# A change to a kernel

A Trainium2 kernel in Tile. Each change is traced through the code before it is run; then its result is given, and at the end why.

## The inputs

The reference program's inputs, by name, type and shape:

~~~text
L0_attn_x: float32 [2, 1024, 256]
L0_attn_Wq: float32 [256, 256]
L0_attn_Wk: float32 [256, 256]
L0_attn_Wv: float32 [256, 256]
L0_attn_Wp: float32 [256, 256]
L0_attn_bp: float32 [256]
L0_ffn_W_fc: float32 [1024, 256]
L0_ffn_W_proj: float32 [256, 1024]
L1_attn_wq_a: float32 [192, 256]
L1_attn_q_a_ln_w: float32 [192]
L1_attn_wq_b: float32 [3072, 192]
L1_attn_wkv_a: float32 [128, 256]
L1_attn_kv_a_ln_w: float32 [64]
L1_attn_wkv_b: float32 [4096, 64]
L1_attn_wo: float32 [256, 2048]
L1_ffn_w1: float32 [704, 256]
L1_ffn_w2: float32 [704, 256]
L1_ffn_w3: float32 [256, 704]
~~~

## The kernel

This version passes the check below. Parts that the changes do not touch are left out, as marked.

~~~python
from contextlib import ExitStack
import concourse.bass as bass
import concourse.tile as tile
from concourse import mybir
from concourse._compat import with_exitstack
from concourse.masks import make_identity
F32 = mybir.dt.float32
BF16 = mybir.dt.bfloat16
AF = mybir.ActivationFunctionType
ALU = mybir.AluOpType
AX = mybir.AxisListType
P = 128
B, S, E = 2, 1024, 256
NT = B * S // P
TB = S // P
KC = E // P
SC = 512
H0, D0 = 16, 16
HID0 = 1024
NH, NOPE, ROPE, VH = 16, 128, 64, 128
LQ, LKV = 192, 64
R2 = LQ - P
NPAIR = NH // 2
# ... lines 24 to 26 left out
QK_SCALE = (NOPE + ROPE) ** -0.5
MASKED = -3.0e38
@with_exitstack
def two_layers(ctx: ExitStack, tc: tile.TileContext, a: dict, out: bass.AP):
# ... lines 31 to 33 left out
    const = ctx.enter_context(tc.tile_pool(name="const", bufs=1))
    small = ctx.enter_context(tc.tile_pool(name="small", bufs=8))
    main = ctx.enter_context(tc.tile_pool(name="main", bufs=1))
    dram1 = ctx.enter_context(tc.tile_pool(name="dram1", bufs=1, space=bass.MemoryType.DRAM))
    x1 = dram1.tile([B * S, E], F32, tag="x1", name="x1")
    x1_d = x1.rearrange("(n p) e -> p n e", p=P)
    x_sb = main.tile([P, NT, E], F32, tag="x", name="x_sb")
    EVEN_ODD = [slice(b * TB + k, (b + 1) * TB, 2) for b in range(B) for k in range(2)]
    def load_x(b):
        for at in EVEN_ODD[2 * b : 2 * b + 2]:
            nc.sync.dma_start(x_sb[:, at, :], x_d[:, at, :])
    load_x(0)
    ident = const.tile([P, P], F32, tag="ident", name="ident")
    make_identity(nc, ident)
    maskz = const.tile([P, SC], BF16, tag="maskz", name="maskz")
# ... lines 49 to 53 left out
    ones = const.tile([P, P], F32, tag="ones", name="ones")
    nc.gpsimd.memset(ones, 1.0)
    eps = {}
    for key, v in (("ln", 1e-5), ("rms0", 1.1920929e-07), ("rms1", 1e-6)):
        eps[key] = const.tile([P, 1], F32, tag=f"eps_{key}", name=f"eps_{key}")
        nc.gpsimd.memset(eps[key], v)
    nc.scalar.activation(small.tile([P, 1], F32, tag="root", name="root"), eps["ln"], AF.Sqrt)
    turn = [0]
    def copy_out(dst, src, scale=None):
        turn[0] += 1
        if turn[0] % 2:
            if scale is None:
                nc.vector.tensor_copy(dst, src)
            else:
                nc.vector.tensor_scalar(dst, src, scale, None, ALU.mult)
        else:
            nc.scalar.activation(dst, src, AF.Copy, scale=1.0 if scale is None else scale)
    QP = NPAIR // 2
    steps = [(b, i, g) for b in range(B) for i in range(TB - 1, TB // 2 - 1, -1) for g in range(2)]
    ready = {}
    def ahead(n):
        b, i, g = steps[n]
        pool = att if n % 2 else main
        qc = pool.tile([P, 2, 2 * QP * P], F32, tag="qc", name="qc").rearrange(
            "p k (h r t) -> p k h r t", h=2, r=QP
        )
        known = (b, i) == steps[0][:2]
        ready[b, i, g] = [
            Query(b, t, g, k if known else None, qc[:, k]) for k, t in enumerate((i, TB - 1 - i))
        ]
        return ready[b, i, g]
    class Query:
        def __init__(self, b, i, g, at, qc):
            self.b, self.i, self.g = b, i, g
            if at is not None:
                self.trig = trig[:, 2 * at], trig[:, 2 * at + 1]
            else:
                self.trig = tuple(
                    att.tile([P, P], F32, tag=key, name=key, bufs=2) for key in ("cosq", "sinq")
                )
                for t, key in zip(self.trig, ("cosq", "sinq")):
                    nc.sync.dma_start(t, a[key][:, i * P : (i + 1) * P])
            self.qc = qc
        def project(self, t):
            b, g = self.b, self.g
            tok = slice(self.i * P, (self.i + 1) * P)
            self.pe, self.lat = t[:, 0], t[:, 1]
            for r in range(QP):
                for dst, lo in ((self.pe, 0), (self.lat, R2)):
                    nc.tensor.matmul(
                        dst[:, r * P : (r + 1) * P], folded["w2"][lo : lo + R2, QP * g + r, :],
                        qnT[b][lo : lo + R2, 1, tok], start=(r == 0), stop=False,
                        tile_position=(lo, 0), skip_group_check=True,
                    )
            for dst, w in ((self.pe, wpe), (self.lat, folded["wm"])):
                for r in range(QP):
                    nc.tensor.matmul(
                        dst[:, r * P : (r + 1) * P], w[:, QP * g + r, :], qnT[b][:, 0, tok],
                        start=False, stop=(r == QP - 1), skip_group_check=True,
                    )
        def latent(self):
            for hh in range(2):
                nc.scalar.copy(
                    self.qc[0:64, hh].rearrange("p r t -> p (r t)"),
                    self.lat[64 * hh : 64 * hh + 64],
                )
        def rotate(self, engines=(nc.gpsimd, nc.gpsimd, nc.gpsimd), room=None):
            one, even, odd = engines
            cos, sin = (t.unsqueeze(1).to_broadcast([P, QP, P]) for t in self.trig)
            t1, t2 = room or (
                att.tile([P, QP, P], F32, tag=key, name=key) for key in ("t1", "t2")
            )
            nc.scalar.copy(t1.rearrange("p r t -> p (r t)"), self.pe)
            self.latent()
            for lo, hi in ((0, 64), (64, 0)):
                nc.scalar.copy(t2[lo : lo + 64], t1[hi : hi + 64])
            one.tensor_tensor(t1, t1, cos, ALU.mult)
            one.tensor_tensor(t2, t2, sin, ALU.mult)
            for hh in range(2):
                for x in range(2):
                    at = 64 * x + 32 * hh
                    (even, odd)[x].tensor_tensor(
                        self.qc[64 + 32 * x : 96 + 32 * x, hh], t1[at : at + 32],
                        t2[at : at + 32], ALU.add,
                    )
    with ExitStack() as scope:
        l0 = scope.enter_context(tc.tile_pool(name="l0", bufs=1))
        l0t = scope.enter_context(tc.tile_pool(name="l0t", bufs=2))
        ps0 = scope.enter_context(tc.tile_pool(name="ps0", bufs=1, space=bass.MemoryType.PSUM))
        dram = scope.enter_context(tc.tile_pool(name="dram0", bufs=1, space=bass.MemoryType.DRAM))
        NG = 4 * B
        GC = 4 * D0
        def ps_pair():
            return ps0.tile([P, 2, SC], F32, tag="s", name="ps_s", bufs=2)
        def ps_bank():
            return ps0.tile([P, SC], F32, tag="m", name="ps_m", bufs=3)
        def keep_warm(n):
            pt = ps_bank()
            for k in range(n):
                nc.tensor.matmul(pt[:, :P], ones, ones, start=(k == 0), stop=(k == n - 1))
        def temp(name):
            return l0t.tile([P, SC], F32, tag="temp", name=name, bufs=6)
        wqkv = main.tile([P, 8 * E], F32, tag="wC", name="wqkv")
# ... lines 157 to 159 left out
        wfc = main.tile([P, KC, HID0], F32, tag="wA", name="wfc")
        wpr = main.tile([P, HID0 // P, E], F32, tag="wB", name="wpr")
        wp = l0.tile([P, KC, E], F32, tag="wp", name="wp")
        bp = l0.tile([P, E], F32, tag="bp", name="bp")
        def load_rest():
            for t, key in ((bp, "bp"), (wpr, "wpr"), (wp, "wp")):
                nc.sync.dma_start(t, a[key])
        half1 = l0.tile([P, P], BF16, tag="half1", name="half1")
# ... lines 168 to 170 left out
        both = l0.tile([P, 2, H0, GC], F32, tag="stage", name="stage")
# ... lines 172 to 174 left out
        both = main.tile([P, 2, TB, P], F32, tag="qc", name="nmx")
# ... lines 176 to 179 left out
        xnT = [main.tile([P, KC, S], F32, tag=f"xnT{b}", name=f"xnT0_{b}") for b in range(B)]
        mv = l0.tile([P, NT, 2], F32, tag="ln_mv", name="ln_mv")
        rstd = l0.tile([P, NT], F32, tag="ln_rstd", name="ln_rstd")
        def ln_stat(n):
            st = small.tile([P, 6], F32, tag="ln_st", name="ln_st")
            nc.vector.bn_stats(st, x_sb[:, n, :])
            nc.vector.bn_aggr(mv[:, n, :], st)
        def ln_root(at):
            nc.scalar.activation(rstd[:, at], mv[:, at, 1], AF.Sqrt, bias=eps["ln"])
        def ln_stats(at):
            for n in range(*at.indices(NT)):
                ln_stat(n)
            ln_root(at)
        def ln_rstd(at):
            nc.vector.reciprocal(rstd[:, at], rstd[:, at])
        def four(g):
            return slice(4 * g, 4 * g + 4)
        def ln_norm(n, step=1, engine=nc.vector, home=None):
            xn = temp("xn") if home else l0t.tile([P, SC], F32, tag="xn", name="xn", bufs=1)
            for k in range(2):
                t = n + k * step
                engine.tensor_scalar(
                    xn[:, k * E : (k + 1) * E], x_sb[:, t, :], mv[:, t, 0:1], rstd[:, t : t + 1],
                    ALU.subtract, ALU.mult,
                )
            return xn
        def ln_turn(xnT, n, xn, step=1):
            pt = ps_bank()
            for k in range(2):
                for kc in range(KC):
                    nc.tensor.transpose(
                        pt[:, (2 * kc + k) * P : (2 * kc + k + 1) * P],
                        xn[:, k * E + kc * P : k * E + (kc + 1) * P], ident,
                    )
            at = n % TB
            to = xnT[n // TB].rearrange("p c (n t) -> p c n t", t=P)[:, :, at : at + step + 1 : step, :]
            nc.scalar.copy(to, pt.rearrange("p (c n t) -> p c n t", c=KC, n=2))
        def ternary(w):
            t = {}
            def begin():
                t["ab"] = l0t.tile([P, SC], BF16, tag="q_ab", name="q_ab", bufs=1)
                nc.scalar.activation(t["ab"], w, AF.Abs)
                t["sg"] = l0t.tile([P, SC], BF16, tag="q_sg", name="q_sg", bufs=1)
                nc.scalar.activation(t["sg"], w, AF.Sign)
            def scale():
                tot = ps_bank()
                nc.tensor.matmul(tot, half1, t["ab"], start=True, stop=True)
                t["sc"] = l0t.tile([P, SC], BF16, tag="q_sc", name="q_sc", bufs=1)
                nc.vector.tensor_scalar(t["sc"], tot, 1.0 / 64, 1e-8, ALU.mult, ALU.max)
                nc.vector.tensor_tensor(t["sg"], t["sg"], t["sc"], ALU.mult)
            def choose():
                nc.vector.scalar_tensor_tensor(
                    t["ab"], t["sc"], 0.5 + 1.0 / 512, t["ab"], ALU.mult, ALU.is_lt
                )
            def put():
                th = temp("q_th")
                nc.vector.tensor_tensor(th, t["ab"], t["sg"], ALU.mult)
                nc.gpsimd.tensor_tensor(th, th, w, ALU.subtract)
                nc.gpsimd.tensor_tensor(w, w, th, ALU.add)
            return begin, scale, choose, put
        rows = {}
        def project(g, i, engine=nc.scalar):
            b, h4 = divmod(g, 4)
            pw = ps_bank()
            for m in range(2):
                for kc in range(KC):
                    nc.tensor.matmul(
                        pw[:, m * E : (m + 1) * E], wqkv[:, i, kc, m * P : (m + 1) * P],
                        xnT[b][:, kc, :].rearrange("p (c h t) -> p c h t", c=4, h=4)[:, :, h4, :],
                        start=(kc == 0), stop=(kc == KC - 1),
                    )
            proj = temp("proj")
            scale = 0.25 if i == 0 else 1.0
            if engine is nc.scalar:
                nc.scalar.activation(proj, pw, AF.Copy, scale=scale)
            else:
                nc.vector.tensor_scalar(proj, pw, scale, None, ALU.mult)
            rows[g, i] = dram.tile([2 * P, E], F32, tag=f"rows{g}{i}", name=f"rows{g}{i}")
            queue = nc.scalar if (g, i) == (0, 0) else nc.sync
            queue.dma_start(
                rows[g, i].rearrange("(m p) t -> p m t", p=P), proj.rearrange("p (m t) -> p m t", m=2)
            )
        heads, values = {}, {}
        def fetch(g, i):
            src = rows[g, i].rearrange("(j d) t -> d j t", d=D0)
            for c in range(4):
                nc.sync.dma_start(stage[i][32 * c : 32 * c + D0], src[:, :, GC * c : GC * (c + 1)])
        def permute(g, i):
            t = l0t.tile([P, S], F32, tag=f"head{i}", name=f"head{i}_{g}", bufs=1 if i == 2 else 3)
            to, fro = t.rearrange("p (t j) -> p t j", j=H0), stage[i].rearrange("p j t -> p t j")
            if g == 0 and i == 1:
                nc.vector.tensor_copy(to, fro)
            elif (g == 0 and i == 0) or (g == 1 and i == 1):
                nc.scalar.copy(to, fro)
            else:
                nc.gpsimd.tensor_copy(to, fro)
            heads[g, i] = t
        def gather(g, i):
            fetch(g, i)
            permute(g, i)
        def turn_values(g, half):
            if half == 0:
                values[g] = l0t.tile([P, TB, P], F32, tag="v", name=f"v_{g}")
            vT = heads[g, 2]
            pt = ps_bank()
            for j in range(4):
                nc.tensor.transpose(
                    pt[:, j * P : (j + 1) * P], vT[:, (4 * half + j) * P : (4 * half + j + 1) * P], ident
                )
            nc.scalar.copy(
                values[g][:, 4 * half : 4 * half + 4, :].rearrange("p j d -> p (j d)"), pt
            )
        def quad(t, c, rows=32):
            return t[32 * c : 32 * c + rows]
        MAXIMA = [(3, 0), (2, 0), (1, 0), (0, 0)] + [(i, 0) for i in range(4, 8)] + [
            (i, SC) for i in (7, 6, 5, 4)
        ]
        WEIGHTS = [(0, j) for j in range(4)] + [(1, j) for j in range(8)]
        WIDTH = [512, 384, 256, 128] + [512] * 4 + [512, 384, 256, 128]
        def maxima(g, n, pair):
            i, k0 = MAXIMA[n]
            w = WIDTH[n]
            k, q = heads[g, 1], heads[g, 0]
            tiles = []
            two = ps_pair() if g == 0 else None
            for c in pair:
                t = ps_bank() if g else two[:, c % 2, :]
                nc.tensor.matmul(
                    t[:, :w], quad(q, c, D0)[:, i * P : (i + 1) * P], quad(k, c, D0)[:, k0 : k0 + w],
                    start=True, stop=True, tile_position=(32 * c, 0),
                )
                tiles.append(t)
            def reduce():
                for c, t in zip(pair, tiles):
                    dst = nmx[g % 2][:, i, 32 * c + D0 : 32 * c + D0 + 1]
                    if k0 + w == (i + 1) * P:
                        junk = temp("junk")
                        nc.vector.tensor_tensor_reduce(
                            junk[:, :w], t[:, :w], maskz[:, SC - w :], -1.0, dst if k0 else 3.0e38,
                            ALU.add, ALU.min, dst,
                        )
                    else:
                        nc.vector.tensor_reduce(dst, t[:, :w], AX.X, ALU.max, negate=True)
            return reduce
        def finish(g, half):
            q = heads[g, 0][:, half * SC : (half + 1) * SC]
            pt = ps_bank()
            for i in range(4):
                nc.tensor.transpose(pt[:, i * P : (i + 1) * P], nmx[g % 2][:, 4 * half + i, :], ident)
            nc.vector.tensor_tensor(q, q, pt, ALU.add)
        held, box = {}, {}
        ctx_n = l0.tile([P, TB, E], F32, tag="ctx_n", name="ctx_n")
        def scores(g, n, pair):
            iq, j = WEIGHTS[n]
            k, q = heads[g, 1], heads[g, 0]
            w = WIDTH[n]
            at = (4 * iq + 4) * P - w
            if (g, n) not in held:
                held[g, n] = l0t.tile([P, 4, SC], F32, tag="p", name="p", bufs=3)
            p = held[g, n]
            t = ps_pair()
            for c in pair:
                nc.tensor.matmul(
                    t[:, c % 2, :w], quad(k, c, D0 + 1)[:, j * P : (j + 1) * P],
                    quad(q, c, D0 + 1)[:, at : at + w],
                    start=True, stop=True, tile_position=(32 * c, 0),
                )
            def weights():
                nc.scalar.activation(p[:, pair[0] : pair[0] + 2, :w], t[:, :, :w], AF.Exp)
                if j >= 4 * iq:
                    nc.gpsimd.affine_select(
                        out=p[:, pair[0] : pair[0] + 2, :P], in_=p[:, pair[0] : pair[0] + 2, :P],
                        compare_op=ALU.is_ge, fill=0.0, base=0,
                        pattern=[[0, 2], [1, P]], channel_multiplier=-1,
                    )
            return weights
        def product(g, n):
            iq, j = WEIGHTS[n]
            w = WIDTH[n]
            p = held[g, n]
            if j == 0:
                box["o"] = ps0.tile([P, SC], F32, tag="o", name="ps_o")
            for c in range(4):
                nc.tensor.matmul(
                    quad(box["o"], c)[:, SC - w :], values[g][:, j, 32 * c : 32 * c + 32], p[:, c, :w],
                    start=(j == 0), stop=(j == 4 * iq + 3), tile_position=(0, 32 * c),
                )
        def take(g, iq):
            box["oT", g, iq] = temp("oT")
            nc.scalar.copy(box["oT", g, iq], box["o"])
        def close(g, iq):
# ... lines 371 to 376 left out
            rinv = l0t.tile([P, 4, 4], F32, tag="rinv0", name="rinv0")
# ... lines 378 to 383 left out
        def project_out(b, i):
# ... lines 385 to 389 left out
            ctxT = l0t.tile([P, 2, P], F32, tag="ctxT", name="ctxT")
            nc.scalar.copy(ctxT.rearrange("p m t -> p (m t)"), pt[:, : 2 * P])
            def rest():
                po = ps_bank()
                for m in range(2):
                    nc.tensor.matmul(
                        po[:, :E], ctxT[:, m, :], wp[:, m, :], start=(m == 0), stop=(m == 1)
                    )
                xt = x_sb[:, b * TB + i, :]
                nc.vector.tensor_tensor(xt, xt, po[:, :E], ALU.add)
            return rest
        NH0 = HID0 // P
        def ffn(n):
            f = {}
            def up(hc):
                if hc == 0:
                    f["acc"] = l0t.tile([P, SC], F32, tag="acc", name="acc")
                if hc % 2 == 0:
                    f["h", hc // 2] = l0t.tile([P, 2, SC], F32, tag="four", name="hT", bufs=4)
# ... lines 409 to 419 left out
                if hc == 0:
                    nc.gpsimd.tensor_tensor(f["acc"], h, h, ALU.mult)
                else:
                    sq = temp("sq")
                    nc.scalar.activation(sq, h, AF.Square)
                    nc.gpsimd.tensor_tensor(f["acc"], f["acc"], sq, ALU.add)
            def stat():
                pr = ps_bank()
                for t in range(4):
                    nc.tensor.matmul(
                        pr[:, t : t + 1], f["acc"][:, t * P : (t + 1) * P], ones[:, 0:1],
                        start=True, stop=True,
                    )
                f["rn"] = small.tile([P, 4], F32, tag="rn", name="rn")
                nc.scalar.activation(f["rn"], pr[:, 0:4], AF.Sqrt, bias=eps["rms0"], scale=1.0 / HID0)
                nc.vector.reciprocal(f["rn"], f["rn"])
            def down(t, e):
                po = ps_bank()
                cols = slice(e * P, (e + 1) * P)
                for hc in range(NH0):
# ... lines 440 to 442 left out
                    )
                    if t + e == 0 and hc == 4:
                        stat()
                xt = x_sb[:, 4 * n + t, cols]
                nc.vector.scalar_tensor_tensor(
                    xt, po[:, :P], f["rn"][:, t : t + 1], xt, ALU.mult, ALU.add
                )
            return [lambda hc=hc: up(hc) for hc in range(NH0)] + [
# ... lines 451 to 458 left out
        ]:
            weight_steps.append(ternary(w))
        xnT1, w1t, st = [], {}, {}
        ssq = l0.tile([P, NT], F32, tag="ssq", name="ssq")
        ssk = l0.tile([P, NT], F32, tag="ssk", name="ssk")
        kT = main.tile([P, B * S], F32, tag="kT", name="kT")
        def load1(key):
            if key == "w1":
                w1t[key] = main.tile([P, 2048], F32, tag="wC", name=key)[
# ... lines 468 to 470 left out
            elif key == "w2":
                w1t[key] = l0.tile([P, KC, HID1P], F32, tag="w2", name=key)
                nc.sync.dma_start(w1t[key], a[key])
            elif key == "w3":
                t = l0.tile([P, 2048], F32, tag="stage", name=key)
                w1t[key] = t[:, : HC1 * E].rearrange("p (c e) -> p c e", c=HC1)
                nc.sync.dma_start(w1t[key], a[key])
            else:
                t = l0t.tile([P, S], F32, tag="head2", name="wa", bufs=1)
                w1t[key] = t[:, : KC * 320].rearrange("p (c e) -> p c e", c=KC)
                nc.sync.dma_start(w1t[key], a[key])
                for k, shape in (("lnq", [P, 2]), ("lnkv", [P, LKV])):
                    w1t[k] = l0.tile(shape, F32, tag=k, name=k)
                    nc.sync.dma_start(w1t[k], a[k])
                for k in ("cosk", "sink"):
                    w1t[k] = l0.tile([P, TB, 32], F32, tag=k, name=k)
                    nc.sync.dma_start(w1t[k], a[k])
        def ternary1(key):
            f = {}
            def part(k):
                w = w1t[key].rearrange("p c h -> p (c h)")
                return w[:, k * SC : (k + 1) * SC]
            def total(k):
                if k == 0:
                    f["tot"] = small.tile([P, 3], F32, tag="tot", name="tot")
                nc.vector.tensor_reduce(
                    f["tot"][:, k : k + 1], part(k), AX.X, ALU.add, apply_absolute_value=True
                )
            def threshold():
                pt = ps_bank()
                for k in range(3):
                    nc.tensor.matmul(
                        pt[:, 0:1], ones, f["tot"][:, k : k + 1], start=(k == 0), stop=(k == 2)
                    )
                f["th"] = small.tile([P, 2], F32, tag="th", name="th")
                for x, sign in enumerate((0.5, -0.5)):
                    nc.vector.tensor_scalar(
                        f["th"][:, x : x + 1], pt[:, 0:1], sign / (HID1 * E), sign * 1e-8,
                        ALU.mult, ALU.add,
                    )
            def below(k):
                f["neg", k] = l0t.tile(
                    [P, SC], BF16, tag=("q_ab", "q_sg", "q_sc")[k], name="neg", bufs=1
                )
                nc.gpsimd.tensor_scalar(f["neg", k], part(k), f["th"][:, 1:2], None, ALU.is_lt)
            def put(k):
                nc.vector.scalar_tensor_tensor(
                    part(k), part(k), f["th"][:, 0:1], f["neg", k], ALU.is_gt, ALU.subtract
                )
# ... lines 520 to 524 left out
        def ffn1(n):
            f = {}
            def up(hc, i):
                if i == 0 and hc % 2 == 0:
                    if n < 3 or hc == 0:
                        f[hc // 2] = l0t.tile([P, 2, SC], F32, tag="four", name="hid", bufs=4)
                    else:
                        if hc == 2:
                            f["two"] = l0t.tile([P, 4, SC], F32, tag="p", name="hid", bufs=3)
# ... lines 534 to 541 left out
                if i == 0:
                    f["sg"] = l0t.tile([P, SC], F32, tag="acc", name="sg")
                    nc.scalar.activation(f["sg"], pw, AF.Tanh, scale=0.5)
                else:
                    nc.vector.scalar_tensor_tensor(
                        f[hc // 2][:, hc % 2, :], f["sg"], 1.0, pw, ALU.add, ALU.mult
                    )
            def down(t, e):
                po = ps_bank()
                cols = slice(e * P, (e + 1) * P)
                for hc in range(HC1):
                    nc.tensor.matmul(
                        po[:, :P], f[hc // 2][:, hc % 2, t * P : (t + 1) * P],
                        w1t["w3"][:, hc, cols], start=(hc == 0), stop=(hc == HC1 - 1),
                    )
                xt = x_sb[:, 4 * n + t, cols]
                nc.vector.scalar_tensor_tensor(xt, po[:, :P], 0.5, xt, ALU.mult, ALU.add)
                if t == 3 and e == 1:
                    nc.sync.dma_start(x1_d[:, 4 * n : 4 * n + 4, :], x_sb[:, 4 * n : 4 * n + 4, :])
            return [lambda hc=hc, i=i: up(hc, i) for hc in range(HC1) for i in range(2)] + [
                lambda t=t, e=e: down(t, e) for t in range(4) for e in range(2)
            ]
        def down1(n):
            b = n // TB
            if n % TB == 0:
                st["qa", b] = l0t.tile([P, 4, SC], F32, tag="p", name="qa", bufs=3).rearrange(
                    "p c s -> p (c s)"
                ).rearrange("p (n r) -> p n r", n=TB)
                st["ckv", b] = l0t.tile([P, TB, P], F32, tag="v", name="ckv")
# ... lines 571 to 586 left out
        def norms1(b=0):
            at = slice(b * TB, (b + 1) * TB)
            for ss, width in ((ssq, LQ), (ssk, LKV)):
# ... lines 590 to 592 left out
                nc.vector.reciprocal(ss[:, at], ss[:, at])
            nc.vector.tensor_scalar(ssq[:, at], ssq[:, at], QK_SCALE, None, ALU.mult)
            for n in range(TB):
                qa = st["qa", b][:, n, :LQ]
                nc.gpsimd.tensor_scalar(
                    qa, qa, ssq[:, b * TB + n : b * TB + n + 1], None, ALU.mult
                )
            qa = st["qa", b]
            nc.gpsimd.tensor_copy(qa[:, :, LQ:], qa[:, :, P:LQ])
        def keys1(b):
            ckv = st["ckv", b]
            kv = main.tile([P, TB, LKV], F32, tag=f"kv{b}", name=f"kv{b}")
# ... lines 605 to 621 left out
            nc.gpsimd.tensor_tensor(ckv[:, :, LKV : LKV + 32], r[0], r[1], ALU.subtract)
            nc.gpsimd.tensor_tensor(ckv[:, :, LKV + 32 :], r[2], r[3], ALU.add)
        def turn_keys(b, n):
            pt = ps_bank()
            for k in range(4):
                nc.tensor.transpose(pt[:, k * P : (k + 1) * P], st["ckv", b][:, n + k, :], ident)
            copy_out(kT[:, b * S + n * P : b * S + (n + 4) * P], pt)
        qnT = {}
        def queries1(b, c, n):
            if b not in qnT:
                qnT[b] = main.tile([P, 2, S], F32, tag=f"xnT{b}", name=f"qnT{b}")
            pt = ps_bank()
            for k in range(4):
                qa = st["qa", b][:, n + k, :]
                nc.tensor.transpose(pt[:, k * P : (k + 1) * P], qa[:, c * P : (c + 1) * P], ident)
            nc.vector.tensor_scalar(
                qnT[b][:, c, n * P : (n + 4) * P], pt, w1t["lnq"][:, c : c + 1], None, ALU.mult
            )
        folded = {}
        def fold_load(p):
            if p == 0:
                wm = main.tile([P, 2, NPAIR, P], F32, tag="wA", name="wm")
                folded["wm"], folded["w2"] = wm[:, 0], wm[:, 1]
                nc.sync.dma_start(folded["w2"][:R2], a["wpe2"])
                folded["wvo"] = main.tile([P, NPAIR, E], F32, tag="wB", name="wvo")
                folded["wo"] = l0.tile([P, 4, 2, E], F32, tag="ctx_n", name="fold_wo")
            t0 = l0t.tile([P, S], F32, tag="head0", name="fold0", bufs=3)
# ... lines 649 to 676 left out
        with tc.manual_schedule():
# ... lines 678 to 682 left out
            for n in (0, 4):
                ln_turn(xnT, n, ln_norm(n, 2, home=temp), 2)
                keep_warm(3)
            ln_stats(odd)
# ... lines 687 to 707 left out
            permute(0, 0)
            turns.append(ln_norm(5, 2, nc.gpsimd))
            fill_up = fill[12:20]
            del fill[12:20]
            def up():
                fill_up.pop(0)()
            up()
            up()
            def root(n):
                ln_root(slice(n, n + 3, 2))
            def norm(n):
                ln_rstd(slice(n, n + 3, 2))
                turns.append(ln_norm(n, 2, nc.gpsimd))
            def turn_norm(n):
                ln_turn(xnT, n, turns.pop(), 2)
            def exp_table():
                e = small.tile([P, 1], F32, tag="root", name="exp")
                nc.scalar.activation(e, eps["ln"], AF.Exp)
# ... lines 726 to 746 left out
            def deal(g, n, part, pieces):
                for k, f in enumerate(pieces):
                    at = 2 * (12 * g + n) + part + k
                    slots.setdefault((at // 24, at % 24 // 2, at % 2), []).append(f)
            def slot(g, n, part):
                for f in slots.pop((g, n, part), ()):
                    f()
# ... lines 754 to 766 left out
            deal(5, 2, 1, [lambda: ln_rstd(slice(0, TB))])
            rest = None
            for g in range(-1, NG + 1):
                this, nxt = 0 <= g < NG, g + 1 < NG
                for n in range(12 if g < NG else 2):
                    k = 12 * g + n - 2
                    if g == NG - 3 and n == 8:
                        fill += ffn1(0) + ffn1(1)
                    if g == -1:
                        for f in [maxima(0, n, pair) for pair in ((0, 1), (2, 3))]:
                            f()
                    elif nxt:
                        for part, (a_, b_) in enumerate((((0, 1), (2, 3)), ((2, 3), (0, 1)))):
                            after = [maxima(g + 1, n, a_), scores(g, n, b_)]
                            for f in after:
                                f()
                            if k >= 0 and part == 0:
                                product(k // 12, k % 12)
                            if part == 0:
                                slot(g, n, 0)
                    else:
                        if this:
                            after = [scores(g, n, pair) for pair in ((2, 3), (0, 1))]
                            for f in after:
                                f()
                            if n % 3 == 0:
                                fill.pop(0)()
                        product(k // 12, k % 12)
                        slot(g, n, 0)
                    if k >= 0 and k % 12 in (3, 11):
                        take(k // 12, (k % 12) // 8)
                    if this:
                        fill.pop(0)()
                    if rest is not None:
                        rest()
                        rest = None
                    for f in first.get((g, n), ()):
                        f()
                    slot(g, n, 1)
                    if this and n in (4, 9):
                        t = 2 * g + (n == 9)
                        nc.gpsimd.tensor_tensor(x_sb[:, t, :], x_sb[:, t, :], bp, ALU.add)
                    if g + 2 < NG:
                        if this and n == 0:
                            fetch(g + 2, 1)
                            fetch(g + 2, 0)
                        if this and n in (2, 3):
                            permute(g + 2, 3 - n)
                        if n == (3 if this else 9):
                            fetch(g + 2, 2)
                        if n == 11:
                            permute(g + 2, 2)
                    if this and n == 1:
                        finish(g, 1)
                    if nxt and n == 6:
                        finish(g + 1, 0)
                    if nxt and n in (8, 10):
                        turn_values(g + 1, (n - 8) // 2)
                    if this and n == 6:
                        close(g, 0)
                    if 0 < g < NG and n == 2:
                        close(g - 1, 1)
                    if g == 4 and n in (3, 4, 5, 7, 8, 9, 10):
                        at = {3: 0, 4: 1, 5: 2, 7: 4, 8: 5, 9: 6, 10: 7}[n]
                        rest = project_out(0, at)
                        if n == 5:
                            rest()
                            rest = project_out(0, 3)
                    if g == 1 and n == 0:
                        load1("w1")
                        load1("w2")
                    if g == NG - 3:
                        if n == 3:
                            xnT1.append(main.tile([P, KC, S], F32, tag="xnT0", name="xnT1_0"))
# ... lines 841 to 844 left out
                    if g == NG - 2:
                        if n == 0:
                            load1("w3")
                        if n == 11:
                            load1("wa")
            assert not slots
            def pump():
                if fill:
                    fill.pop(0)()
            close(NG - 1, 1)
            side = [lambda n=n: down1(n) for n in range(TB)]
            for i in range(TB):
                f = project_out(B - 1, i)
                if rest is not None:
                    rest()
                rest = f
                if i < 6:
                    pump()
# ... lines 863 to 868 left out
                if i == 5:
                    ln_rstd(four(2))
                    xnT1.append(main.tile([P, KC, S], F32, tag="xnT1", name="xnT1_1"))
# ... lines 872 to 875 left out
                if i == 7:
                    ln_turn(xnT1, 10, xn)
            rest()
            ln_stat(NT - 1)
            ln_root(four(3))
# ... lines 881 to 900 left out
            while fill:
                k = len(fill)
                pump()
                for _ in range(-(-len(side) // k)):
                    side.pop(0)()
                if k == 17:
                    wpe = main.tile([P, 8 * E], F32, tag="wC", name="wpe")
# ... lines 908 to 910 left out
                    nc.sync.dma_start(wpe, a["wpe"])
                    for k_, i in enumerate((TB - 1, 0)):
                        for x_, key in enumerate(("cosq", "sinq")):
                            nc.sync.dma_start(
                                trig[:, 2 * k_ + x_], a[key][:, i * P : (i + 1) * P]
                            )
                    maskw = maskw.bitcast(BF16)
                    nc.gpsimd.memset(maskw[:, : S - P], 0.0)
                    nc.gpsimd.tensor_copy(maskw[:, S - P :], maskz[:, SC - P :])
                    def query(k):
                        q = ready[steps[0]][k]
                        q.project(ps_pair())
                        q.rotate(
                            room=[temp("t").rearrange("p (r t) -> p r t", r=QP) for _ in range(2)]
                        )
                    ahead(0)
# ... lines 927 to 930 left out
            vrep = main.tile([P, B * S // 32, LKV], F32, tag="x", name="vrep")
# ... lines 932 to 940 left out
    with ExitStack() as scope:
        att = scope.enter_context(tc.tile_pool(name="att1", bufs=1))
        ps = scope.enter_context(tc.tile_pool(name="ps1", bufs=1, space=bass.MemoryType.PSUM))
        NH2 = NH // 2
        NSB = 4 * (TB + 1)
        NCY = 4
        def pair(name):
            return ps.tile([P, 2, SC], F32, tag="s", name=f"ps_{name}", bufs=2)
        class Step:
            pass
        def new_step(b, i, g):
            s = Step()
            s.b, s.g = b, g
            s.blocks = (i, TB - 1 - i)
            s.nsb = 4 * (i + 1)
            s.pT = att.tile([P, NSB, NH2, 32], F32, tag="pT", name="pT", bufs=2)
            s.rsum = att.tile([P, 2, NH2], F32, tag="rsum", name="rsum", bufs=2)
            s.p, s.q = {}, ready[b, i, g]
            return s
        def scores(s, k, hs):
            w = P * (s.blocks[k] + 1)
            sc = pair("s").rearrange("p k c -> p (k c)")
            pp = att.tile([P, S], F32, tag="p", name="p", bufs=3)
            for j, h in enumerate(hs):
                for n0 in range(0, w, SC):
                    n1 = min(n0 + SC, w)
                    nc.tensor.matmul(
                        sc[:, j * SC + n0 : j * SC + n1], s.q[k].qc[:, h // QP, h % QP, :],
                        kT[:, s.b * S + n0 : s.b * S + n1], start=True, stop=True,
                    )
            for j, h in enumerate(hs):
                p = s.p[k, h] = pp[:, j * SC : j * SC + w]
                nmax = small.tile([P, 1], F32, tag="nmax", name="nmax")
                nc.vector.tensor_tensor_reduce(
                    p, sc[:, j * SC : j * SC + w], maskw[:, S - w :], -1.0, 3.0e38, ALU.add, ALU.min,
                    nmax,
                )
                nc.scalar.activation(
                    p, p, AF.Exp, bias=nmax, scale=-1.0, accum_out=s.rsum[:, k, h : h + 1]
                )
        def turn_over(s, k, h):
            at = slice(0, s.nsb) if k == 0 else slice(s.nsb, NSB)
            nc.vector.transpose(s.pT[:, at, h, :], s.p[k, h])
        def inverse(s):
            rinv = att.tile([P, 2, NH2], F32, tag="rinv", name="rinv", bufs=2)
            nc.vector.reciprocal(rinv, s.rsum)
            s.rb = att.tile([P, 2, QP, 2, 64], F32, tag="rb", name="rb")
            for k in range(2):
                nc.gpsimd.tensor_copy(
                    s.rb[:, k],
                    rinv[:, k].rearrange("p (h r) -> p r h", h=2).unsqueeze(3).to_broadcast(
                        [P, QP, 2, 64]
                    ),
                )
        def inverse_T(s, k, pr):
            for r in range(QP):
                nc.tensor.transpose(
                    pr[:, r * P : (r + 1) * P], s.rb[:, k, r].rearrange("p h d -> p (h d)"), ident
                )
            if k == 0:
                s.rT = att.tile([P, 2, SC], F32, tag="rT", name="rT")
            return lambda: nc.scalar.copy(s.rT[:, k], pr)
        def product(s, at):
            if at == 0:
                s.o = ps.tile([P, 4, SC], F32, tag="o", name="ps_o")
            k = int(at >= s.nsb)
            sb, n = (at, s.nsb) if k == 0 else (at - s.nsb, NSB - s.nsb)
            for hh in range(2):
                for c in range(4):
                    nc.tensor.matmul(
                        s.o[64 * hh : 64 * hh + 64, c, k * P : (k + 1) * P],
                        vrep[32 * c : 32 * c + 32, s.b * 32 + sb, :],
                        s.pT[32 * c : 32 * c + 32, at, QP * hh : QP * hh + QP, :],
                        start=(sb == 0), stop=(sb == n - 1), tile_position=(32 * c, 64 * hh),
                    )
        def normalize(s, k):
            if k == 0:
                s.xT = att.tile([P, 2, QP, P], F32, tag="xT", name="xT")
            nc.vector.tensor_tensor(
                s.xT[:, k].rearrange("p r (c y) -> p r c y", c=4),
                s.o[:, :, k * P : (k + 1) * P].rearrange("p c (r y) -> p r c y", r=QP),
                s.rT[:, k].rearrange("p (r c y) -> p r c y", r=QP, c=4), ALU.mult,
            )
        held = {}
        def fetch_x(s):
            if s.g == 0:
                held["x"] = att.tile([P, 2, E], F32, tag="xin", name="xin")
                for k, i in enumerate(s.blocks):
                    nc.sync.dma_start(held["x"][:, k], x1_d[:, s.b * TB + i, :])
        def output(s, k, po):
            for r in range(QP):
                nc.tensor.matmul(
                    po, s.xT[:, k, r, :], folded["wvo"][:, QP * s.g + r, :],
                    start=(r == 0), stop=(r == QP - 1),
                )
            x = held["x"][:, k]
            def add():
                nc.vector.tensor_tensor(x, x, po, ALU.add)
                if s.g == 1:
                    nc.sync.dma_start(out_d[:, s.b * TB + s.blocks[k], :], x)
            return add
        with tc.manual_schedule():
            prev, older = None, None
            def values(n0, n1):
                for sb in range(n0, n1):
                    product(prev, sb)
            for at in range(len(steps)):
                s = new_step(*steps[at])
                nxt = ahead(at + 1) if at + 1 < len(steps) else ()
                for c in range(NCY):
                    wide = [2 * c, 2 * c + 1]
                    share = (c * NSB // NCY, (c + 1) * NSB // NCY) if prev is not None else (0, 0)
                    if c == 0 and older is not None:
                        normalize(older, 0)
                        fetch_x(older)
                    scores(s, 0, wide[:1])
                    if c == 0:
                        if older is not None:
                            normalize(older, 1)
                        if prev is not None:
                            inverse(prev)
                        scores(s, 0, wide[1:])
                        scores(s, 1, wide)
                        values(*share)
                    else:
                        values(*share)
                        scores(s, 1, wide)
                        turn_over(s, 0, wide[0])
                        scores(s, 0, wide[1:])
                    k = c // 2
                    q, after = None, []
                    if c % 2 == 0:
                        if nxt:
                            q = nxt[k]
                            q.project(pair("t"))
                    elif prev is not None:
                        t = pair("t")
                        if older is not None:
                            after.append(output(older, k, t[:, 0, :E]))
                        after.append(inverse_T(prev, k, t[:, 1]))
                    if c == 0:
                        turn_over(s, 0, wide[0])
                        turn_over(s, 0, wide[1])
                        turn_over(s, 1, wide[0])
                        turn_over(s, 1, wide[1])
                    else:
                        turn_over(s, 1, wide[0])
                        turn_over(s, 1, wide[1])
                        for f in after:
                            f()
                        turn_over(s, 0, wide[1])
                    if q is not None:
                        q.rotate()
                older, prev = prev, s
            for k in range(2):
                normalize(older, k)
                if k == 0:
                    fetch_x(older)
            inverse(prev)
            mid = prev.nsb // 2
            values(0, mid)
            for k in range(2):
                t = pair("t")
                after = [output(older, k, t[:, 0, :E]), inverse_T(prev, k, t[:, 1])]
                for f in after:
                    f()
                if k == 0:
                    values(mid, prev.nsb)
            normalize(prev, 0)
            mid = (prev.nsb + NSB) // 2
            values(prev.nsb, mid)
            t = pair("t")
            output(prev, 0, t[:, 0, :E])()
            values(mid, NSB)
            normalize(prev, 1)
            t = pair("t")
            output(prev, 1, t[:, 0, :E])()
def _layout(i):
    import numpy as np
    i = {k: np.asarray(v) for k, v in i.items()}
    a = {"x": i["L0_attn_x"].reshape(B * S, E)}
    def rows_first(w):
        return w.reshape(-1, P, w.shape[1]).transpose(1, 0, 2)
    for key in ("q", "k", "v"):
        a[f"w{key}"] = rows_first(i[f"L0_attn_W{key}"].T)
    a["wp"] = rows_first(i["L0_attn_Wp"].T)
    a["bp"] = np.tile(i["L0_attn_bp"], (P, 1))
    a["wfc"] = rows_first(i["L0_ffn_W_fc"].T)
    a["wpr"] = rows_first(i["L0_ffn_W_proj"].T)
    a["wa"] = rows_first(np.concatenate([i["L1_attn_wq_a"], i["L1_attn_wkv_a"]]).T)
    wb = i["L1_attn_wq_b"].reshape(NH, NOPE + ROPE, LQ)
    a["wbn"] = wb[:, :NOPE].transpose(1, 0, 2)
    x = np.stack([wb[:, NOPE::2], wb[:, NOPE + 1 :: 2]], axis=1).reshape(NPAIR, 2, 2, 32, LQ)
    w = x.transpose(0, 2, 1, 3, 4).reshape(NPAIR * P, LQ).T
    a["wpe"], a["wpe2"] = w[:P].reshape(P, NPAIR, P), w[P:].reshape(LQ - P, NPAIR, P)
    wkv = i["L1_attn_wkv_b"].reshape(NH, NOPE + VH, LKV)
    a["wka"] = wkv[:, :NOPE].transpose(1, 0, 2)
    a["wva"] = wkv[:, VH:].transpose(1, 0, 2)
    a["wo"] = i["L1_attn_wo"].T.reshape(NH, VH, E).transpose(1, 0, 2)
    lnq = i["L1_attn_q_a_ln_w"]
    a["lnq"] = np.stack([lnq[:P], np.tile(lnq[P:], 2)], axis=1)
    a["lnkv"] = np.tile(i["L1_attn_kv_a_ln_w"], (P, 1))
    for key in ("w1", "w2"):
        w = i[f"L1_ffn_{key}"].T
        a[key] = rows_first(np.concatenate([w, np.zeros((E, HID1P - HID1), w.dtype)], axis=1))
    w = i["L1_ffn_w3"].T
    a["w3"] = rows_first(np.concatenate([w, np.zeros((HID1P - HID1, E), w.dtype)]))
    f32 = np.float32
    inv = f32(1.0) / np.power(f32(10000.0), np.arange(0, ROPE, 2, dtype=f32) / f32(ROPE))
    ang = np.arange(S, dtype=f32)[:, None] * inv[None, :].astype(f32)
    cos, sin = np.cos(ang).astype(f32), np.sin(ang).astype(f32)
    a["cosk"] = cos.reshape(TB, P, 32).transpose(1, 0, 2)
    a["sink"] = sin.reshape(TB, P, 32).transpose(1, 0, 2)
    a["cosq"] = np.concatenate([cos.T] * 4)
    a["sinq"] = np.concatenate([-sin.T] * 2 + [sin.T] * 2)
    return {k: np.ascontiguousarray(v) for k, v in a.items()}
def kernel(**inputs):
# ... lines 1158 to 1161 left out
    for name, v in _layout(inputs).items():
        arrays[f"in_{name}"] = v
        args[name] = nc.dram_tensor(
            f"in_{name}", v.shape, mybir.dt.from_np(v.dtype), kind="ExternalInput"
        ).ap()
    out = nc.dram_tensor("out", (B, S, E), F32, kind="ExternalOutput").ap()
# ... lines 1168 to 1172 left out
~~~

## The check

Each version is built for the chip and then run in the instruction-level simulator with its race detector on. The run must end, and the outputs must be finite and agree with the reference within bounds. A version can fail by a data race, a semaphore race, a deadlock, NaN or inf, wrong values, a read of memory that it has not written, or a refusal by the build. The simulator fills memory that was never written with NaN and refuses most reads of bytes that still belong to an earlier tile. Tile gives a tile its slot at its first write; tiles of one tag take their slots in the order in which the code first writes them, while other ready work may be reordered; a deadlock over slots is found when the kernel is built.

## Change 1, to the kernel above

~~~diff
--- before.py
+++ after.py
@@ -997,11 +997,11 @@
                 nc.tensor.transpose(
                     pr[:, r * P : (r + 1) * P], s.rb[:, k, r].rearrange("p h d -> p (h d)"), ident
                 )
-            if k == 0:
+            if not hasattr(s, "rT"):
                 s.rT = att.tile([P, 2, SC], F32, tag="rT", name="rT")
             return lambda: nc.scalar.copy(s.rT[:, k], pr)
         def product(s, at):
-            if at == 0:
+            if not hasattr(s, "o"):
                 s.o = ps.tile([P, 4, SC], F32, tag="o", name="ps_o")
             k = int(at >= s.nsb)
             sb, n = (at, s.nsb) if k == 0 else (at - s.nsb, NSB - s.nsb)
@@ -1014,7 +1014,7 @@
                         start=(sb == 0), stop=(sb == n - 1), tile_position=(32 * c, 64 * hh),
                     )
         def normalize(s, k):
-            if k == 0:
+            if not hasattr(s, "xT"):
                 s.xT = att.tile([P, 2, QP, P], F32, tag="xT", name="xT")
             nc.vector.tensor_tensor(
                 s.xT[:, k].rearrange("p r (c y) -> p r c y", c=4),
@@ -1022,18 +1022,19 @@
                 s.rT[:, k].rearrange("p (r c y) -> p r c y", r=QP, c=4), ALU.mult,
             )
         held = {}
-        def fetch_x(s):
+        def fetch_x(s, home=None):
             if s.g == 0:
-                held["x"] = att.tile([P, 2, E], F32, tag="xin", name="xin")
+                held["x"] = home or att.tile([P, 2, E], F32, tag="xin", name="xin")
                 for k, i in enumerate(s.blocks):
                     nc.sync.dma_start(held["x"][:, k], x1_d[:, s.b * TB + i, :])
+            s.x = held["x"]
         def output(s, k, po):
             for r in range(QP):
                 nc.tensor.matmul(
                     po, s.xT[:, k, r, :], folded["wvo"][:, QP * s.g + r, :],
                     start=(r == 0), stop=(r == QP - 1),
                 )
-            x = held["x"][:, k]
+            x = s.x[:, k]
             def add():
                 nc.vector.tensor_tensor(x, x, po, ALU.add)
                 if s.g == 1:
@@ -1047,23 +1048,32 @@
             for at in range(len(steps)):
                 s = new_step(*steps[at])
                 nxt = ahead(at + 1) if at + 1 < len(steps) else ()
+                end = at + 1 == len(steps)
                 for c in range(NCY):
                     wide = [2 * c, 2 * c + 1]
                     share = (c * NSB // NCY, (c + 1) * NSB // NCY) if prev is not None else (0, 0)
+                    narrow_last = c == 0 or 2 * s.blocks[1] + 2 == TB
                     if c == 0 and older is not None:
-                        normalize(older, 0)
+                        for k in range(2):
+                            normalize(older, k)
                         fetch_x(older)
                     scores(s, 0, wide[:1])
                     if c == 0:
-                        if older is not None:
-                            normalize(older, 1)
+                        scores(s, 0, wide[1:])
                         if prev is not None:
                             inverse(prev)
-                        scores(s, 0, wide[1:])
+                    values(*share)
+                    if end and c == NCY - 1:
+                        for k in range(2):
+                            normalize(prev, k)
+                    if narrow_last:
+                        if c > 0:
+                            scores(s, 0, wide[1:])
+                        turn_over(s, 0, wide[0])
+                        if c == 0:
+                            turn_over(s, 0, wide[1])
                         scores(s, 1, wide)
-                        values(*share)
                     else:
-                        values(*share)
                         scores(s, 1, wide)
                         turn_over(s, 0, wide[0])
                         scores(s, 0, wide[1:])
@@ -1073,16 +1083,30 @@
                         if nxt:
                             q = nxt[k]
                             q.project(pair("t"))
+                        elif c == 2:
+                            after.append(inverse_T(prev, 1, pair("t")[:, 1]))
+                            home = main.tile([P, 2, 2 * QP * P], F32, tag="qc", name="xin")
+                            fetch_x(prev, home[:, 0, : 2 * E].rearrange("p (k e) -> p k e", k=2))
                     elif prev is not None:
                         t = pair("t")
                         if older is not None:
                             after.append(output(older, k, t[:, 0, :E]))
-                        after.append(inverse_T(prev, k, t[:, 1]))
-                    if c == 0:
-                        turn_over(s, 0, wide[0])
+                        if not (end and k == 1):
+                            after.append(inverse_T(prev, k, t[:, 1]))
+                    if narrow_last and c > 0:
                         turn_over(s, 0, wide[1])
-                        turn_over(s, 1, wide[0])
-                        turn_over(s, 1, wide[1])
+                    if end and c == NCY - 1:
+                        t = pair("t")
+                        after.append(output(prev, 0, t[:, 0, :E]))
+                    if narrow_last:
+                        order = ((1, wide[0]), (1, wide[1])) if c == 0 or end else ()
+                        for k_, h in order:
+                            turn_over(s, k_, h)
+                        for f in after:
+                            f()
+                        if not order:
+                            turn_over(s, 1, wide[0])
+                            turn_over(s, 1, wide[1])
                     else:
                         turn_over(s, 1, wide[0])
                         turn_over(s, 1, wide[1])
@@ -1092,29 +1116,21 @@
                     if q is not None:
                         q.rotate()
                 older, prev = prev, s
-            for k in range(2):
-                normalize(older, k)
-                if k == 0:
-                    fetch_x(older)
+            fetch_x(prev)
             inverse(prev)
-            mid = prev.nsb // 2
-            values(0, mid)
-            for k in range(2):
+            values(prev.nsb, NSB)
+            t = pair("t")
+            for k in (1, 0):
+                inverse_T(prev, k, t[:, k])()
+            t = pair("t")
+            add = output(older, 1, t[:, 0, :E])
+            normalize(prev, 1)
+            add()
+            values(0, prev.nsb)
+            normalize(prev, 0)
+            for k in (1, 0):
                 t = pair("t")
-                after = [output(older, k, t[:, 0, :E]), inverse_T(prev, k, t[:, 1])]
-                for f in after:
-                    f()
-                if k == 0:
-                    values(mid, prev.nsb)
-            normalize(prev, 0)
-            mid = (prev.nsb + NSB) // 2
-            values(prev.nsb, mid)
-            t = pair("t")
-            output(prev, 0, t[:, 0, :E])()
-            values(mid, NSB)
-            normalize(prev, 1)
-            t = pair("t")
-            output(prev, 1, t[:, 0, :E])()
+                output(prev, k, t[:, 0, :E])()
 def _layout(i):
     import numpy as np
     i = {k: np.asarray(v) for k, v in i.items()}
~~~

### Trace

1. The hunks, in order.
 - `inverse_T`, `product` and `normalize` now create `rT`, `o` and `xT` by `hasattr`, so either k may come first. Tags are "rT" and "xT" (SBUF) and "o" (PSUM, 4 banks).
 - `fetch_x` takes a `home` and stores `s.x`; `output` reads `s.x`.
 - In the loop, `end` and `narrow_last` appear. Both `normalize(older, k)` calls come at c == 0, `values` comes before block 1's scores, and `normalize(prev, k)` is added at the last c of the last step.
 - In the `nxt` branch, the last step gains `inverse_T(prev, 1, ...)` at c == 2 and a `home` under main's tag "qc".
 - The turn-over order changes, and the last step gains `output(prev, 0, ...)` at c == 3.
 - The tail is rewritten with block 1 first.

2. Step numbers. `steps` has 2 * 4 * 2 = 16 entries. At at = 15, s is step 15 (b=1, i=4, g=1), `prev` is 14 (g=0) and `older` is 13 (g=1). With i = 4, `blocks` = (4, 3) and 2*3+2 = 8 = TB, so `narrow_last` is true for every c. With i = 7 it is true only at c = 0.

3. Are both halves of `rT` written before `normalize(older, k)` at c = 0? For step n, c = 1 and c = 3 of step n+1 run `inverse_T(prev, 0)` and `inverse_T(prev, 1)`, and step n+2 reads them. For step 14, c = 1 of step 15 gives k = 0. `nxt` is `()` there, so c = 2 takes `elif c == 2` and gives k = 1. At c = 3, `not (end and k == 1)` skips a repeat. Each closure goes into `after`, which the narrow branch runs. The halves exist before `normalize(prev, k)` at c = 3.

4. Are all products of step 14 done before that `normalize(prev, k)`? NSB = 36, and the share at c = 3 is (27, 36), placed by `values(*share)` just above. Yes.

5. `s.x`. Step 13 receives `held["x"]` at c = 0 of step 15, which is the tile that step 12 fetched. At c = 2, `fetch_x(prev, home...)` replaces `held["x"]`, but step 13 keeps its own name. Step 14 is g = 0, so the DMA is issued into `home[:, 0, :512]` viewed as [P, 2, 256]. Step 15's `fetch_x(prev)` in the tail picks up the same view. Step 14's adds for k = 0 (c = 3) and k = 1 (`add()`) both precede step 15's adds and stores. The values line up.

6. The slot of `home`. Main's "qc" has bufs=1, and its previous holder is `ahead(14)` (even n). Its last readers are the scores of step 14, all earlier than step 15. Step 15's query is in `att`. Both tiles have the same shape, so no space is added and no later reader of the old tile remains. This slot is handed over in order.

7. Turn-overs and `p` (bufs=3). At c > 0 in the narrow branch three tiles are written: block 0 w0, block 0 w1 and block 1. w0 is turned before block 1's scores, and w1 and block 1 are turned afterwards, before the next c needs more than one slot. Each (k, h) is turned once: `order` is used at c = 0 or `end`, and `if not order` covers the rest. Nothing is lost.

8. PSUM flags in the tail. `values(prev.nsb, NSB)` runs k = 1 with `start=(sb == 0)`, then k = 0 does the same in the same banks but other columns. The Trainium skill's PSUM page says `first_mm` clears bits over the bank and quadrants but not data. Group k = 1 has already finished, so its sums survive.

9. `xT` slots. `s.xT = att.tile([P, 2, QP, P], F32, tag="xT", name="xT")` has no bufs, and the pool is `bufs=1`: one slot. For a middle trip, at = 8: `normalize(older=6)` comes at c = 0, and the `output` readers of step 5's xT were at c = 1 and c = 3 of step 7. That is in order. In the tail, `add = output(older, 1, ...)` issues its matmuls on step 14's xT before `normalize(prev, 1)` first writes step 15's. That is also in order.

10. The same question at at = 15, c = 3. Code order is `scores(s, 0, wide[:1])`, `values`, `normalize(prev, k)`, `scores(s, 0, wide[1:])`, `turn_over`, `scores(s, 1, wide)`, `t = pair("t")`, `output(older, k, t[:, 0, :E])`. `normalize(14, 0)` first writes 14's xT. The matmuls of `output(13, 1)` still read `s.xT[:, 1, r, :]` of step 13, and they come later. The only slot cannot be released until those matmuls run, so a VectorE instruction waits for later TensorE work.

11. Can TensorE reach those matmuls while VectorE stands there? Tag "s" has bufs=2. Number the pairs:
 - p4: c = 2 inverse transpose, freed by a ScalarE copy.
 - p5: `scores(0, w0)`, freed by a VectorE reduce placed before `normalize`.
 - p6: `scores(0, w1)`, takes one of those slots.
 - p7: `scores(1, wide)`, takes the other.
 - p8: `t` for `output(13, 1)`, needs p6 or p7 released.
 The releases of p6 and p7 come from `nc.vector.tensor_tensor_reduce`, and both are placed after `normalize(14, 0)` on VectorE.

12. The cycle: `normalize(14, 0)` waits for the release of xT 13; that waits for `output(13, 1)`; that waits for a slot of "s"; that waits for the reduces of p6 and p7; those sit behind `normalize(14, 0)` on VectorE. The Trainium skill's PSUM page gives VectorE's queue as strict FIFO, so once that order is fixed nothing opens the cycle. PSUM offers no third pair: 2 × 2 banks for "s" plus 4 for "o" fill all 8.

13. Could the scheduler move the reduces ahead of `normalize`? They are other tags' work and would be ready, so a free reordering would escape. The block sits under `tc.manual_schedule()`, whose name and use suggest that written order is kept; its implementation is not printed. The cycle is therefore strong but not certain.

14. The remaining places. `home or att.tile(...)` relies on the truth value of a view, and nothing printed makes it false. "rT" of step 15 is first written in the tail, after `normalize(14)` read the old one. "o" of step 15 starts after the same reads. No further inversion appears.

15. Weighing. Values, flags and fetches trace correctly. The one fault is the early `normalize(prev, k)` at the last c, which needs the single xT slot while step 13's last output is still ahead and itself needs VectorE. The forecast is a slot deadlock found at build, with a pass possible only if the scheduler lets the reduces overtake.

Verdict before the run: it deadlocks (chance of passing: 17 in 100).

### Result

The version deadlocked.

~~~text
DeadlockException: Deadlock detected!
Tile xT_13575 (needed by I-13576, InstTensorTensor from kernel.py::1019) is waiting for a slot of tag 'xT' (without tag= or offset=, a tile's tag is its name) of pool 'att1' (bufs=1); all of that tag's slots are held by xT_13165.
Tile ps_t_13596 (needed by I-13597, InstMatmult from kernel.py::1033) is waiting for a slot of tag 's' of pool 'ps1' (bufs=2); all of that tag's slots are held by ps_s_13578, ps_s_13586.
If the tiles on a line above must be live at the same time, raise bufs= for their tag or give some of them another tag.
  line 1184, in kernel: with tile.TileContext(nc) as tc:
~~~

## Trying a fix

Step 12 found it: `xT_13575`, wanted by I-13576 at line 1019 while `xT_13165` holds the tag, is step 14's tile; `ps_t_13596`, wanted by the matmul at line 1033, is `output(13, 1)`, blocked by `ps_s_13578` and `ps_s_13586`. Step 13's last output must precede the early `normalize(prev, k)`, without another xT slot.

~~~diff
--- before.py
+++ after.py
@@ -1085,13 +1085,14 @@
                             q.project(pair("t"))
                         elif c == 2:
-                            after.append(inverse_T(prev, 1, pair("t")[:, 1]))
+                            t = pair("t")
+                            after.append(output(older, 1, t[:, 0, :E]))
+                            after.append(inverse_T(prev, 1, t[:, 1]))
                             home = main.tile([P, 2, 2 * QP * P], F32, tag="qc", name="xin")
                             fetch_x(prev, home[:, 0, : 2 * E].rearrange("p (k e) -> p k e", k=2))
-                    elif prev is not None:
+                    elif prev is not None and not (end and k == 1):
                         t = pair("t")
                         if older is not None:
                             after.append(output(older, k, t[:, 0, :E]))
-                        if not (end and k == 1):
-                            after.append(inverse_T(prev, k, t[:, 1]))
+                        after.append(inverse_T(prev, k, t[:, 1]))
                     if narrow_last and c > 0:
                         turn_over(s, 0, wide[1])
~~~

In step 15 the matmuls of `output(13, 1)` now come at c == 2, in the unused bank of the inverse's pair, so xT 13 is free before c == 3 writes xT 14. `normalize(13, 1)` ran at c == 0, and step 13 keeps its own `s.x`. No tile is added, and c == 3 takes one pair fewer. The add joins the copy before the pair's release, both ahead of need. The remaining risk is a fault in the rewritten tail, hidden so far. Chance of passing: 86 in 100.

The patched version passed the check.

The run confirms that with step 13's last output at c == 2 the build completes and the check passes; the patched version was not run on a chip. The patch cures the fault and keeps the early `normalize(prev, k)`. It gives up the work of `output(older, 1, ...)` between the last scores and `output(prev, 0, ...)`. The printed tail needs no such mend, since its output already precedes `normalize(prev, 1)`. The run tested the three edits together.

## Why change 1 failed

The message shows a tile that waits for the only slot of its tag. A slot is released only after the last use of the tile that holds it. An engine that keeps its written order cannot pass a waiting write to do the work which that reader needs.

Before the change, the loop called `normalize` only at c == 0, after both outputs of the preceding xT. The old tail likewise issued `output(older, k, ...)` for both k before `normalize(prev, 0)`.

On a chip. The build stops while the instructions are being ordered, so no program exists and nothing reaches a chip.

The trace in hindsight. Steps 9 to 12 decided it, and they hold: the single slot, the later reader and the two occupied pairs are what the message reports. Step 13 left open whether the reduces could overtake `normalize`; the result settles that they did not. The pass of the patched version also bears out the other hand-overs that the trace found in order, in the loop and in the rewritten tail, as far as this check tests them.

To carry over. When the first write to a tile of a one-slot tag is moved earlier, look at each use of the previous tile that now comes after it in the code. None may be queued behind the moved write on its engine, or need, directly or through other engines, a slot or a result that work queued behind that write must give.
